# A change to a kernel

A Trainium2 kernel in raw Bass. Each change is traced through the code before it is run; then its result is given, and at the end why.

## The inputs

From the reference program:

~~~python
kernel_name = 'mk_macaron_d2_jaxref_r8_be6ae6'
~~~

The reference program's inputs, by name, type and shape:

~~~text
L0_attn_x: float32 [16, 512, 128]
L0_attn_WQ: float32 [128, 128]
L0_attn_WK: float32 [128, 128]
L0_attn_WV: float32 [128, 128]
L0_ffn_Wg: float32 [128, 8]
L0_ffn_bg: float32 [8]
L0_ffn_W1: float32 [8, 128, 512]
L0_ffn_b1: float32 [8, 512]
L0_ffn_W2: float32 [8, 512, 128]
L0_ffn_b2: float32 [8, 128]
L1_attn_W_in: float32 [512, 128]
L1_attn_conv_w1: float32 [256, 4]
L1_attn_conv_b1: float32 [256]
L1_attn_conv_w2: float32 [256, 4]
L1_attn_conv_b2: float32 [256]
L1_attn_conv_gates: float32 [2]
L1_attn_W_x: float32 [96, 256]
L1_attn_W_dt: float32 [256, 64]
L1_attn_b_dt: float32 [256]
L1_attn_A_log: float32 [256, 16]
L1_attn_D_param: float32 [256]
L1_attn_W_out: float32 [128, 256]
L1_ffn_gate_w: float32 [128, 8]
L1_ffn_w1: float32 [8, 128, 512]
L1_ffn_b1: float32 [8, 512]
L1_ffn_w2: float32 [8, 512, 128]
L1_ffn_b2: float32 [8, 128]
L1_ffn_gamma: float32 [128]
L1_ffn_beta: float32 [128]
~~~

## The kernel

This version passes the check below. Parts that the changes do not touch are left out, as marked.

~~~python
import concourse.bass as bass
from concourse import mybir
from contextlib import ExitStack
F32 = mybir.dt.float32
BF16 = mybir.dt.bfloat16
I32 = mybir.dt.int32
U32 = mybir.dt.uint32
ALU = mybir.AluOpType
ACT = mybir.ActivationFunctionType
AX = mybir.AxisListType
P = 128
BATCH, SEQ, D = 16, 512, 128
TOKENS = BATCH * SEQ
# ... lines 14 to 22 left out
BIGS, SMALLS = TOKENS * TOPK // BLOCK, EXPERTS - 1
NBLK = BIGS + SMALLS
EDGES = EXPERTS + 1
# ... lines 26 to 29 left out
SPREAD = BLOCK // P
# ... lines 31 to 41 left out
DT = INNER // P
# ... lines 43 to 46 left out
    def turn(self, i, per, turns):
        self.base, self.start, self.per, self.turns = i * per, self.n, per, turns
    def leave(self):
        assert self.n - self.start == self.per, (self.n - self.start, self.per)
        self.n = self.start + self.per * self.turns
        self.base = None
    def link(self, ins):
        ins.then_inc(self.sem, 1)
        self.n += 1
        at = self.n
        yield
        self.eng.wait_ge(self.sem, at if self.base is None else self.base + at)
    def __call__(self, ins):
        straight(self.link(ins))
def straight(*parts):
    for part in parts:
        for _ in part:
            pass
def then(*parts):
    for part in parts:
        yield from part
def weave(*parts):
    parts = list(parts)
    while parts:
        for part in list(parts):
            if next(part, parts) is parts:
                parts.remove(part)
class Between:
    def __init__(self):
        self.parts = []
    def begin(self, part):
        if next(part, self) is not self:
            self.parts.append(part)
        return part
    def end(self, part):
# ... lines 82 to 92 stand in the diff
        while self.parts:
            self.step()
class Core:
    pass
class Stage:
    def __init__(self, nc, name):
        self.nc, self.name, self.ctx, self.sems = nc, name, ExitStack(), []
    def sem(self, n):
        self.sems.append(self.nc.alloc_semaphore(f"{self.name}_{n}"))
        return self.sems[-1]
    def sb(self, n, shape, dtype=F32):
        return self.ctx.enter_context(self.nc.sbuf_tensor(f"{self.name}_{n}", shape, dtype))
    def pb(self, n, shape, dtype=F32):
        return self.ctx.enter_context(self.nc.psum_tensor(f"{self.name}_{n}", shape, dtype))
    def block(self):
        return self.ctx.enter_context(self.nc.Block())
    def __enter__(self):
        return self
    def __exit__(self, *error):
        self.ctx.__exit__(*error)
        if error[0] is None:
            self.nc.clear_and_free_semaphores(self.sems)
            self.nc.all_engine_barrier()
def rows_of(x, t, n=1):
    v = x[:, bass.ds(t, n), :]
    return v.rearrange("p a d -> p (a d)") if n == 1 else v
def sequences(eng, body, chain=None, links=0, steps=BATCH, tail=1):
    turns = (steps - 3 - tail) // 2
    for s in range(3):
        body(s, s % 2, s // 2, s == 0, False)
    with eng.Fori(0, turns) as i:
        if chain is not None:
            chain.turn(i, links, turns)
        body(i * 2 + 3, 1, i + 1, False, False)
        body(i * 2 + 4, 0, i + 2, False, False)
        if chain is not None:
            chain.leave()
    for s in range(steps - tail, steps):
        body(s, s % 2, s // 2, False, s == steps - 1)
# ... lines 132 to 149 left out
        yield from chain.link(nc.vector.scalar_tensor_tensor(out=o, in0=o, scalar=0.25, in1=o, op0=ALU.mult, op1=ALU.mult))
        yield from chain.link(nc.vector.scalar_tensor_tensor(out=v, in0=v, scalar=1.0 / D, in1=o, op0=ALU.mult, op1=ALU.add))
# ... lines 152 to 165 left out
        yield from chain.link(nc.vector.scalar_tensor_tensor(out=newton, in0=root, scalar=-0.5, in1=root, op0=ALU.mult, op1=ALU.mult))
        yield from chain.link(nc.vector.tensor_tensor(newton, newton, shifted, ALU.mult))
        yield from chain.link(nc.vector.scalar_tensor_tensor(out=rstd, in0=newton, scalar=1.5, in1=root, op0=ALU.add, op1=ALU.mult))
# ... lines 169 to 177 left out
class Router:
# ... lines 179 to 240 left out
    def dve_0(self, nc, dve, chain, s, b, turn):
        k, n = self.k, self.norm
        t0, T = self.cut(s)
        yield from n.dve_finish(nc, dve, chain, s)
        last = n.dve_scales(nc, s)
        if not self.first:
            yield from chain.link(nc.vector.scalar_tensor_tensor(out=n.back[:, 0:T], in0=n.mean[:, 0:T], scalar=-0.25, in1=n.rstd[:, 0, 0:T], op0=ALU.mult, op1=ALU.mult))
            last = nc.vector.scalar_tensor_tensor(out=n.rstd[:, 0, 0:T], in0=n.rstd[:, 0, 0:T], scalar=0.5, in1=k.ones_row[:, 0:T], op0=ALU.mult, op1=ALU.add)
        last.then_inc(n.scaled, 1)
        self.free(dve, b, turn)
        nc.vector.tensor_tensor(self.rows(s, b)[:, :, D], k.token[:, bass.ds(t0, T)], k.zeros[:, 0:T], ALU.add)
# ... lines 252 to 287 left out
    def dve_2a(self, nc, dve, chain, s, b):
        T = self.cut(s)[1]
        L, top, src = self.L[:, 0:T, :], self.top[:, 0:T], self.psL(b)[:, 0:T * EXPERTS].rearrange("p (t e) -> p t e", t=T)
        dve.wait_ge(self.scored, s + 1)
        if self.first:
            yield from chain.link(nc.vector.tensor_tensor(L, src, self.k.bg[:, :].rearrange("p (a e) -> p a e", a=1).to_broadcast([P, T, EXPERTS]), ALU.add))
            src = L
        yield from chain.link(nc.vector.tensor_reduce(top, src, AX.X, ALU.max))
        nc.vector.tensor_tensor(L, src, self.wide(top, T), ALU.subtract).then_inc(self.centred, 1)
    def act_2(self, nc, act, s):
        T = self.cut(s)[1]
        act.wait_ge(self.centred, s + 1)
        nc.scalar.activation(self.prob[:, 0:T, :], self.L[:, 0:T, :], ACT.Exp).then_inc(self.exped, 1)
    def dve_2b(self, nc, dve, chain, s, b):
        T = self.cut(s)[1]
        k, prob, work, hot, top, inv = self.k, self.prob[:, 0:T, :], self.work[:, 0:T, :], self.hot[:, 0:T, :], self.top[:, 0:T], self.inv[:, 0:T]
        rank = k.small[:, 0:EXPERTS].rearrange("p (a e) -> p a e", a=1).to_broadcast([P, T, EXPERTS])
        dve.wait_ge(self.exped, s + 1)
        for c in range(TOPK):
            h, pv = hot[:, :, c * EXPERTS:(c + 1) * EXPERTS], self.pv[:, c, 0:T]
            yield from chain.link(nc.vector.tensor_reduce(pv, prob, AX.X, ALU.max))
            yield from chain.link(nc.vector.tensor_tensor(work, prob, self.wide(pv, T), ALU.is_equal))
            yield from chain.link(nc.vector.tensor_tensor(work, work, rank, ALU.mult))
            yield from chain.link(nc.vector.tensor_reduce(top, work, AX.X, ALU.max))
            yield from chain.link(nc.vector.tensor_tensor(h, work, self.wide(top, T), ALU.is_equal))
            if c == 0:
                yield from chain.link(nc.vector.scalar_tensor_tensor(out=prob, in0=h, scalar=-4.0, in1=prob, op0=ALU.mult, op1=ALU.add))
        nc.vector.tensor_tensor(self.hot_bf[:, 0:T, :], hot, self.all4(k.small[:, SIGN:SIGN + TOPK * EXPERTS], T), ALU.mult).then_inc(self.chosen, 1)
        yield from chain.link(nc.vector.tensor_tensor(inv, self.pv[:, 0, 0:T], self.pv[:, 1, 0:T], ALU.add))
        yield from chain.link(nc.vector.reciprocal(inv, inv))
        for c in range(TOPK):
            nc.vector.scalar_tensor_tensor(out=self.rows(s, b)[:, :, D + 1 + c], in0=self.pv[:, c, 0:T], scalar=0.5, in1=inv, op0=ALU.mult, op1=ALU.mult)
    def pe_2(self, nc, pe, s, b):
        psP, W, T = self.psP(b), TOPK * EXPERTS, self.cut(s)[1]
        pe.wait_ge(self.chosen, s + 1)
        for j in range(T + 1):
            for i in range(j):
                last = nc.tensor.matmul(psP[:, j * W:(j + 1) * W], self.k.ones[:, :], self.hot_bf[:, i, :], start=(i == 0), stop=(j == T and i == T - 1))
            if j < T:
                last = nc.tensor.matmul(psP[:, j * W:(j + 1) * W], self.k.before[:, :], self.hot_bf[:, j, :], start=(j == 0), stop=True)
        last.then_inc(self.placed, 1)
    def dve_2c(self, nc, dve, chain, s, b):
        k, W, T = self.k, TOPK * EXPERTS, self.cut(s)[1]
        psP, pos, row = self.psP(b), self.pos[:, 0:T, :], self.row[:, 0:T, :]
        dve.wait_ge(self.placed, s + 1)
        yield from chain.link(nc.vector.tensor_tensor(pos, psP[:, 0:T * W].rearrange("p (t c) -> p t c", t=T), self.all4(self.run[:, :], T), ALU.add))
        nc.vector.tensor_tensor(self.run[:, :], psP[:, T * W:(T + 1) * W], self.run[:, :], ALU.add).then_inc(self.counted, 1)
        yield from chain.link(nc.vector.tensor_tensor(pos, pos, self.hot[:, 0:T, :], ALU.mult))
        yield from chain.link(nc.vector.tensor_reduce(row, pos.rearrange("p t (c e) -> p t c e", c=TOPK), AX.X, ALU.add))
        nc.vector.tensor_tensor(self.ids(s, b), row.rearrange("p t c -> p (t c)"), k.zeros[:, 0:TOPK * T], ALU.add).then_inc(self.rowed, 1)
# ... lines 338 to 343 left out
    def pool(self, pool, s, b):
        for i in range(self.copies(s)):
            self.pool_one(pool, s, b, i)
    def pool_one(self, pool, s, b, i):
        if i == 0:
            pool.wait_ge(self.rowed, s + 1)
            pool.sem_inc(self.taken, 1)
        pool.indirect_dma_start(out=self.k.xslots[:, :], out_offset=bass.IndirectOffsetOnAxis(ap=self.ids(s, b)[:, i:i + 1].bitcast(U32), axis=0),
                                in_=self.rows(s, b)[:, i // 2, :], in_offset=None, bounds_check=self.last_row, oob_is_err=False).then_inc(self.scattered[0 if self.whole else b], 16)
    def dve_tables(self, nc, dve, chain, st):
# ... lines 354 to 359 left out
        reached, part = (st.sb(f"r_{n}", [P, NBLK, 2, EDGES]) for n in ("reached", "part"))
# ... lines 361 to 403 left out
        chain(nc.vector.scalar_tensor_tensor(out=base[:, 1, 1:E + 1], in0=units[:, 0, :], scalar=float(HALF), in1=start[:, :], op0=ALU.mult, op1=ALU.add))
        chain(nc.vector.tensor_scalar(base[:, :, 1:E + 1], base[:, :, 1:E + 1], float(-DUMP), None, ALU.add))
        chain(nc.vector.tensor_tensor(row_step[:, :, :], base[:, :, 1:], base[:, :, 0:E + 1], ALU.subtract))
        chain(nc.vector.tensor_tensor(flat(part[:, :, :, :]), flat(reached[:, :, :, :]), all_blocks(row_step[:, :, :]), ALU.mult))
        chain(nc.vector.tensor_reduce(row_f[:, :], flat(part[:, :, :, :]), AX.X, ALU.add))
        chain(nc.vector.tensor_tensor(in_big[:, :], in_big[:, :], k.place[:, :], ALU.mult))
        chain(nc.vector.scalar_tensor_tensor(out=row_f[:, :], in0=in_big[:, :], scalar=float(DUMP), in1=row_f[:, :], op0=ALU.add, op1=ALU.add))
        nc.vector.tensor_copy(k.block_row[:, :], row_f[:, :])
        chain(nc.vector.tensor_tensor(flat(part[:, :, :, :]), flat(reached[:, :, :, :]), all_blocks(k.owner_step[:, :, :]), ALU.mult))
        chain(nc.vector.tensor_reduce(owner_f[:, :], flat(part[:, :, :, :]), AX.X, ALU.add))
# ... lines 414 to 474 left out
def route_stage(nc, k, name, source, first, x=None, here=(), blank=(), w=None):
    with Stage(nc, name) as st:
        st.sems.extend(here)
        psT, psL, psP = st.pb("psT", [P, 2 * SEQ_TILES * P]), st.pb("psL", [P, 2, BANK]), st.pb("psP", [P, BANK])
        R = Router(st, k, first, lambda b: psT[:, :], lambda b: psL[:, b % 2, :], lambda b: psP[:, :], STEPS)
# ... lines 480 to 484 left out
            nothing = st.sb("nothing", [P, BLOCK])
# ... lines 486 to 490 left out
        def _(dve):
# ... lines 492 to 503 left out
            straight(R.dve_0(nc, dve, chain, 0, 0, 0))
            for s in range(last + 1):
                if s < last:
                    stats(s + 1)
                straight(R.dve_2a(nc, dve, chain, s, s))
                if s < last:
                    straight(R.dve_0(nc, dve, chain, s + 1, s + 1, 0))
                straight(R.dve_2b(nc, dve, chain, s, s))
                straight(R.dve_2c(nc, dve, chain, s, s))
# ... lines 513 to 530 left out
        def _(act):
            act.preload_act_table_set("natural_log_exp_and_others")
            def head(s):
                R.norm.act_root(nc, act, s)
                if s > 0:
                    R.act_2(nc, act, s - 1)
# ... lines 537 to 542 left out
            R.act_2(nc, act, last)
# ... lines 544 to 618 left out
def load_stage(nc, k, x, here, consts, l0_bg, gate_w, gamma, beta):
    with Stage(nc, "load") as st:
# ... lines 621 to 646 left out
        def _(dve):
# ... lines 648 to 662 left out
            nc.vector.tensor_copy(k.before[:, :], raw[:, 0:P])
            nc.vector.tensor_copy(k.causal[:, :], raw[:, P:2 * P])
            nc.vector.tensor_copy(k.ident_bf[:, :], raw[:, 2 * P:3 * P])
def blocks_stage(nc, k, name, pack, down_bias, gelu, target, affine=False):
    with Stage(nc, name) as st:
# ... lines 668 to 686 left out
        parts = lambda j: 1 if isinstance(j, int) and j >= BIGS else SPREAD
        rows = lambda j: parts(j) * P
# ... lines 689 to 699 left out
        def _(sp):
            def load(j, q, waits):
# ... lines 702 to 706 left out
                sp.dma_start(xs[:, q, 0:parts(j), :], k.xslots[bass.ds(r, rows(j)), :].rearrange("(p s) d -> p s d", p=P)).then_inc(x_ready[q], 16)
# ... lines 708 to 719 left out
        def _(pool):
            last_row = pool.to_reg(NOWHERE - 1)
            def one(j, q, t):
                pool.wait_ge(y_ready, j + 1)
                pool.sem_inc(sent, 1)
                for s in range(parts(j)):
# ... lines 726 to 731 left out
        def _(pe):
            def flip_in(j, q, t):
                pe.wait_ge(x_ready[q], t * 16 + 16)
                for s in range(parts(j)):
                    last = nc.tensor.transpose(psX[:, s * P:(s + 1) * P], xs[:, q, s, 0:D], k.ident[:, :])
                last.then_inc(x_flipped, 1)
            def one(j, q, t):
# ... lines 739 to 747 left out
                for f in range(FT):
                    pe.wait_ge(h_ready, j * FT + f + 1)
                    for s in range(parts(j)):
                        last = nc.tensor.matmul(psY[:, b, s * D:(s + 1) * D], H[:, b, f, s * P:(s + 1) * P], W[:, q, HIDDEN + f * D:HIDDEN + (f + 1) * D],
                                                start=(f == 0 and s == 0), stop=(f == FT - 1 and s == parts(j) - 1))
# ... lines 753 to 768 left out
        def _(dve):
# ... lines 770 to 776 left out
            def meant(j, q, t):
                if not (isinstance(t, int) and t == 0):
                    dve.wait_ge(stored[q], scatters(q, t) * 16 if isinstance(t, int) else t * SPREAD * 16)
                b, n, middle = q % 2, parts(j), k.middle[:, bass.ds(j, 1)]
# ... lines 781 to 786 left out
            def one(j, q, t):
                b, n = q % 2, parts(j)
# ... lines 789 to 800 left out
def attention_stage(nc, k, wqkv, source):
    with Stage(nc, "att") as st:
        sem, sb, pb = st.sem, st.sb, st.pb
        w_ready, linked, normed, flipped, turned, q_summed, k_summed, v_summed, qk_ready, v_ready = map(
            sem, ("w_ready", "linked", "normed", "flipped", "turned", "q_summed", "k_summed", "v_summed", "qk_ready", "v_ready"))
# ... lines 806 to 812 left out
        hole, S, E, PT = (sb(n, [P, 2, SEQ]) for n in ("hole", "S", "E", "PT"))
# ... lines 814 to 824 left out
        R = Router(st, k, True, None, lambda b: psR[:, 0:8 * EXPERTS], lambda b: psR[:, 256:], tiles_of(pairs), ring=True)
# ... lines 826 to 829 left out
        there = lambda s: 0 <= s < BATCH
# ... lines 831 to 844 left out
        def _(pe):
# ... lines 846 to 856 left out
            def project_q(s):
                if s > 0:
                    pe.wait_ge(v_ready, s)
# ... lines 860 to 880 left out
            def weigh(s, b, i):
                t = s * ST + i
                pe.wait_ge(p_turned, t + 1)
                if i == 0:
                    pe.wait_ge(v_ready, s + 1)
# ... lines 886 to 890 left out
            def body(s, b):
                due, placing = ends.get(s - 2), ends.get(s - 3)
                for i in range(ST):
                    if i + 1 < ST:
                        scores(s, b, i + 1)
                    elif there(s + 1):
# ... lines 897 to 899 left out
                    elif there(s - 1):
# ... lines 901 to 903 left out
                    elif there(s - 1):
                        weigh(s - 1, 1 - b, i + 2)
                    if i == 0 and due is not None:
                        if there(s + 1):
                            pe.wait_ge(turned, s + 2)
                        R.pe_flip_half(nc, pe, due, due % 2, 0, psT)
                    if i == 1:
                        if due is not None:
                            if not single(due):
                                pe.wait_ge(v_ready, s + 1)
# ... lines 914 to 917 left out
                        if there(s + 1):
# ... lines 919 to 921 left out
                        if there(s + 1):
                            project_q(s + 1)
                    if i == 2:
                        if there(s + 1):
# ... lines 926 to 928 left out
                    if i == 3:
                        if due is not None and quick(due):
                            places(due)
                        if there(s + 2):
# ... lines 933 to 958 left out
        def _(act):
# ... lines 960 to 976 left out
            def project_v(s, b):
                act.wait_ge(v_summed, s + 1)
                nc.scalar.activation(V[:, b, :, :], psQ[:, :].rearrange("p (a d) -> p a d", a=4), ACT.Copy).then_inc(v_ready, 1)
# ... lines 980 to 985 left out
            def body(s, b):
                due, fresh = ends.get(s - 2), ends.get(s - 1)
                for i in range(ST):
# ... lines 989 to 996 left out
                    elif there(s - 1):
                        turn_p(s - 1, ST - 1)
                    if i == 0:
# ... lines 1000 to 1003 left out
                        if s % 2 == 0 and there(s + 2):
                            N.act_root(nc, act, group_of[s + 2])
                    if i == 1:
                        if due is not None and not single(due):
                            R.act_turn_half(nc, act, due, 1, psQ)
                        if there(s + 1):
                            project_qk(s + 1, 1 - b)
                    if i == 2:
                        if there(s + 1):
                            project_v(s + 1, 1 - b)
                        if due is not None:
                            R.act_2(nc, act, due)
                        if there(s + 2):
# ... lines 1017 to 1019 left out
                    if i == 3:
                        if there(s + 2):
# ... lines 1022 to 1037 left out
            R.act_2(nc, act, g - 1)
# ... lines 1039 to 1041 left out
            R.act_2(nc, act, g)
        @block.vector
        def _(dve):
# ... lines 1045 to 1050 left out
            def normalize(g):
                yield from N.dve_finish(nc, dve, chain, g)
                N.dve_scales(nc, g).then_inc(N.scaled, 1)
# ... lines 1054 to 1077 left out
            straight(measure(0), normalize(0), measure(1), normalize(1))
            for s in range(BATCH):
# ... lines 1080 to 1082 left out
                small.step()
                if s == 0:
                    stats = small.begin(measure(2, 3))
                elif s % 2 and there(s + 3):
                    small.begin(measure(s + 3, s + 4))
                if there(s - 1):
                    small.under(finish(s - 1, 2))
                    small.step()
                small.under(mask(s, 1))
                small.step()
                if there(s - 1):
                    small.under(finish(s - 1, 3))
                    small.step()
                if s % 2 == 0 and ahead is not None:
                    if stats is not None:
                        small.end(stats)
                    small.begin(normalize(ahead))
                if fresh is not None:
                    stats = small.begin(renormalize(fresh))
                if due is not None:
                    scoring = small.begin(R.dve_2a(nc, dve, chain, due, due % 2))
                small.under(mask(s, 2))
                small.step()
                if placing is not None and not quick(placing):
                    small.begin(R.dve_2c(nc, dve, chain, placing, placing % 2))
                if due is not None:
                    small.end(scoring)
                    choosing = small.begin(R.dve_2b(nc, dve, chain, due, due % 2))
                small.under(finish(s, 0))
                small.step()
# ... lines 1113 to 1115 left out
                small.step()
                if fresh is not None:
                    small.end(stats)
                    small.begin(R.dve_0(nc, dve, chain, fresh, fresh % 2, fresh // 2))
                if due is not None and quick(due):
                    small.begin(R.dve_2c(nc, dve, chain, due, due % 2))
                small.under(finish(s, 1))
                small.step()
            small.finish()
            s, g = BATCH - 1, len(pairs) - 1
            straight(finish(s, 2), R.dve_2a(nc, dve, chain, g - 1, (g - 1) % 2), finish(s, 3))
            weave(R.dve_2b(nc, dve, chain, g - 1, (g - 1) % 2), renormalize(g))
            weave(R.dve_2c(nc, dve, chain, g - 1, (g - 1) % 2), R.dve_0(nc, dve, chain, g, g % 2, g // 2))
            straight(R.dve_2a(nc, dve, chain, g, g % 2), R.dve_2b(nc, dve, chain, g, g % 2), R.dve_2c(nc, dve, chain, g, g % 2))
            R.dve_tables(nc, dve, chain, st)
def scan_stage(nc, k, source):
    with Stage(nc, "ssm") as st:
# ... lines 1133 to 1137 left out
        absv, soft = pre[:, 0:DT, :], pre[:, DT:, :]
        zs, xc, delta = (sb(n, [P, 2, DT, SEQ]) for n in ("zs", "xc", "delta"))
        low = sb("low", [RANK + 2 * STATES, SEQ])
        v, rest = sb("v", [P, DT, SEQ]), sb("rest", [P, DT, SEQ])
# ... lines 1142 to 1153 left out
        R = Router(st, k, False, lambda b: psR[:, :], lambda b: psR[:, 0:4 * EXPERTS], lambda b: psR[:, 256:])
        linked, setup, closed, normed, flipped, turned, fronted, emptied, z_fronted, z_done, silu_done, mixes, mixed = map(
            sem, "linked setup closed normed flipped turned fronted emptied z_fronted z_done silu_done mixes mixed".split())
        projected, low_ready, one_ready, less_ready, dt_summed, v_half, v_ready, abs_ready, u_ready, l_ready, rest_ready, sized, delta_ready, ux_ready = map(
            sem, "projected low_ready one_ready less_ready dt_summed v_half v_ready abs_ready u_ready l_ready rest_ready sized delta_ready ux_ready".split())
# ... lines 1159 to 1162 left out
        there = lambda s: 0 <= s < BATCH
# ... lines 1164 to 1171 left out
                sp.dma_start(k.bc_rows[b], low[RANK:, :]).then_inc(rows_out, 16)
                sp.wait_ge(rows_out, s * 16 + 16)
                both = k.bc_rows[b].rearrange("(a k n) t -> a k n t", a=1, k=2)
                for c in range(CHUNKS):
                    if s > 0 or c >= SLOTS:
                        sp.wait_ge(hc_ready, s * NB + (c - SLOTS + 1) * CHUNK)
                    sp.dma_start(BC[:, c % SLOTS, :, :, :], both[:, :, c * CHUNK:(c + 1) * CHUNK, :].to_broadcast([P, 2, CHUNK, SEQ])).then_inc(bc_ready[c % SLOTS], 16)
                if s + 3 < BATCH:
                    G.load(sp, s + 3)
            for s in range(3):
                G.load(sp, s)
            for s in range(BATCH):
                spread(s, s % 2)
            R.sp_pads(nc, sp, empty, cleared)
        @block.tensor
        def _(pe):
            def keep_busy(out, times, n=SEQ):
                for _ in range(times):
                    nc.tensor.matmul(out[:, 0:n], k.ident[:, :], Wtap[:, 0, 0:2, :].rearrange("p a c -> p (a c)")[:, 0:n], start=True, stop=True)
            def gather(s):
                if s >= 2:
                    pe.wait_ge(emptied, s * 4 - 2)
                G.pe(nc, pe, s, s % 2, s // 2, psR)
            def flip(s):
                pe.wait_ge(normed, s + 1)
                at_least(pe, v_ready, s)
                for j in range(ST):
                    last = nc.tensor.transpose(psA[:, j * P:(j + 1) * P], xn[:, j, :], k.ident[:, :])
                last.then_inc(flipped, 1)
            def conv(s, g, out):
                c, dt = g // DT, g % DT
                if g == 0:
                    pe.wait_ge(turned, s + 1)
                if g == 1 and s > 0:
                    pe.wait_ge(mixed, s * DT)
                    pe.wait_ge(G.taken, s + 1)
                    at_least(pe, R.centred, s - 2)
                if g >= 2 and s > 0:
                    pe.wait_ge(emptied, s * 4 + g if g == 3 else s * 4 + 1)
                for t in range(TAPS):
                    back = (TAPS - 1 - t) * (c + 1)
                    last = nc.tensor.matmul(out, Wtap[:, c, t, dt * P:(dt + 1) * P], hT[:, PAD - back:PAD - back + SEQ], start=(t == 0), stop=(t == TAPS - 1))
                last.then_inc(fronted, 1)
            def conv_z(s, dt, out):
                if s > 0:
                    pe.wait_ge(emptied if dt == 0 else z_done, s * 4 + 4 if dt == 0 else s * DT + 1)
                nc.tensor.matmul(out, Win[:, INNER + dt * P:INNER + (dt + 1) * P], hT[:, PAD:PAD + SEQ], start=True, stop=True).then_inc(z_fronted, 1)
            def mix_first(dt, out):
                pe.wait_ge(emptied, 2 * dt + 2)
                pe.wait_ge(G.taken, 2)
                nc.tensor.matmul(out[:, :], mixer[:, 0, :], pre[:, dt, :], start=True, stop=False)
                nc.tensor.matmul(out[:, :], mixer[:, 1, :], pre[:, DT + dt, :], start=False, stop=True).then_inc(mixes, 1)
            def mix(s):
                pe.wait_ge(silu_done, s)
                pe.wait_ge(z_done, s * DT + DT)
                for dt, out in enumerate((psA, psR)):
                    if dt == 1:
                        pe.wait_ge(G.taken, min(s + 2, BATCH))
                        at_least(pe, added, s - 1)
                        at_least(pe, R.counted, s - 3)
                    nc.tensor.matmul(out[:, :], mixer[:, 0, :], pre[:, dt, :], start=True, stop=False)
                    nc.tensor.matmul(out[:, :], mixer[:, 1, :], pre[:, DT + dt, :], start=False, stop=True).then_inc(mixes, 1)
            def project(s, b):
                pe.wait_ge(mixed, s * DT + DT)
                for dt in range(DT):
                    last = nc.tensor.matmul(psA[0:RANK + 2 * STATES, :], Wx[:, dt, :], xc[:, b, dt, :], start=(dt == 0), stop=(dt == DT - 1))
                last.then_inc(projected, 1)
            def steps(s, dt, out=psA):
                if dt == 0:
                    pe.wait_ge(low_ready, s + 1)
                elif s > 0:
                    pe.wait_ge(v_half, s + 1)
                nc.tensor.matmul(out[:, :], Wdt[:, dt * P:(dt + 1) * P], low[0:RANK, :], start=True, stop=True).then_inc(dt_summed, 1)
            def out(s, to=psR):
                pe.wait_ge(y_ready, s + 1)
                pe.wait_ge(G.taken, min(s + 4, BATCH))
# ... lines 1248 to 1267 left out
                pe.wait_ge(added, s + 1)
                pe.wait_ge(mixed, min(s + 3, BATCH) * DT)
                at_least(pe, R.counted, s)
                R.pe_1a(nc, pe, s, s % 2)
            def places(s):
                pe.wait_ge(added, min(s + 2, LAST))
                R.pe_2(nc, pe, s, s % 2)
            pe.wait_ge(setup, 1)
            keep_busy(psY[:, 0, :], 2)
            gather(0)
            keep_busy(psY[:, 0, :], 2)
            pe.wait_ge(G.taken, 1)
            gather(1)
            keep_busy(psY[:, 0, :], 3)
            flip(0)
            for g in (0, 2, 1):
                conv(0, g, fronts[0][g])
            mix_first(0, psA)
            conv(0, 3, fronts[0][3])
            conv_z(0, 0, fronts[1][0])
            mix_first(1, psR)
            conv_z(0, 1, fronts[1][1])
            project(0, 0)
            steps(0, 0)
            steps(0, 1, psR)
            flip(1)
            conv(1, 0, psA[:, :])
            conv(1, 1, psR[:, :])
            for s in range(BATCH):
                b = s % 2
                before, after, later, older = there(s - 1), there(s + 1), there(s + 2), there(s - 2)
                for n in range(NB):
                    if n == 0 and before:
                        total(s - 1, 1 - b, NB - 2)
                        total(s - 1, 1 - b, NB - 1)
# ... lines 1303 to 1308 stand in the diff
                        gather(s + 2)
                    if n == 1 and after:
                        conv(s + 1, 2, psA[:, :])
                    if n == 2 and before:
                        out(s - 1)
                    if n == 3 and after:
                        conv(s + 1, 3, psA[:, :])
                    if n in (4, 5) and after:
                        conv_z(s + 1, n - 4, psA[:, :])
# ... lines 1318 to 1333 stand in the diff
                    if n == 14 and later:
                        conv(s + 2, 0, psA[:, :])
                    if n == 15 and later:
                        conv(s + 2, 1, psR[:, :])
            keep_busy(psA, 1)
            total(LAST, 1, NB - 2)
            total_last()
            keep_busy(psA, 1)
            out(LAST, psA)
            places(LAST - 1)
            pe.wait_ge(h_ready, BATCH * NB)
            keep_busy(psX[:, 0, :], 6)
            logits(LAST)
            keep_busy(psX[:, 0, :], 1, SEQ // 2)
            R.pe_1b(nc, pe, LAST, 1)
            R.pe_2(nc, pe, LAST, 1)
        @block.scalar
        def _(act):
            def to_hT(s):
                act.wait_ge(flipped, s + 1)
                nc.scalar.activation(hT[:, PAD:], psA[:, :], ACT.Copy).then_inc(turned, 1)
            def empty(s, g, front):
                act.wait_ge(fronted, s * 4 + g + 1)
                at_least(act, sized, s)
                nc.scalar.activation(pre[:, g, :], front, ACT.Identity, bias=col[:, g % DT, g // DT:g // DT + 1]).then_inc(emptied, 1)
            def silu_first():
                act.preload_act_table_set("silu_and_others")
                for i, g in enumerate((0, 2, 1, 3)):
                    act.wait_ge(fronted, i + 1)
                    nc.scalar.activation(pre[:, g, :], fronts[0][g], ACT.Silu, bias=col[:, g % DT, g // DT:g // DT + 1]).then_inc(emptied, 1)
            def silu_gate():
                for dt in range(DT):
                    act.wait_ge(z_fronted, dt + 1)
                    nc.scalar.activation(zs[:, 0, dt, :], fronts[1][dt], ACT.Silu).then_inc(z_done, 1)
                act.preload_act_table_set("natural_log_exp_and_others")
            def silu(s, b, front):
# ... lines 1370 to 1373 left out
                act.wait_ge(emptied, s * 4 + 4)
# ... lines 1375 to 1386 left out
            def size(s, dt, front=psA):
                act.wait_ge(dt_summed, s * DT + dt + 1)
                nc.scalar.activation(absv[:, dt, :], front[:, :], ACT.Abs, bias=col[:, dt, 2:3]).then_inc(abs_ready, 1)
                nc.scalar.activation(v[:, dt, :], front[:, :], ACT.Relu, bias=col[:, dt, 2:3]).then_inc(v_half if dt == 0 else v_ready, 1)
            def soften(s):
                act.wait_ge(abs_ready, s * DT + DT)
                nc.scalar.activation(soft, absv, ACT.Exp, scale=-1.0).then_inc(u_ready, 1)
                act.wait_ge(u_ready, s + 1)
                nc.scalar.activation(rest[:, :, :], soft, ACT.Identity, bias=1.0).then_inc(one_ready, 1)
                act.wait_ge(one_ready, s + 1)
                nc.scalar.activation(rest[:, :, :], rest[:, :, :], ACT.Copy, bias=-1.0).then_inc(less_ready, 1)
            def lengthen(s):
                act.preload_act_table_set("natural_log")
                act.wait_ge(u_ready, s + 1)
                nc.scalar.activation(absv, soft, ACT.Ln, bias=1.0).then_inc(l_ready, 1)
                act.preload_act_table_set("natural_log_exp_and_others")
            def decay(s, b, n):
                if n == 0:
                    act.wait_ge(delta_ready, s + 1)
                at_least(act, h_ready, s * NB + n - RA + 1)
                for dt in range(DT):
                    last = nc.scalar.activation(dA[:, n % RA, dt, 1:], delta[:, b, dt, 1:], ACT.Exp, scale=A[:, dt, n:n + 1])
                last.then_inc(dA_ready, 1)
            def normal(s):
                N.act_apply(nc, act, xn, s).then_inc(normed, 1)
            act.preload_act_table_set("natural_log_exp_and_others")
            act.wait_ge(setup, 1)
            N.act_root(nc, act, 0)
            normal(0)
            to_hT(0)
            N.act_root(nc, act, 1)
            normal(1)
            silu_first()
            to_xc(0, 0)
            silu_gate()
            to_low(0)
            size(0, 0)
            size(0, 1, psR)
            soften(0)
            lengthen(0)
            to_hT(1)
            decay(0, 0, 0)
            decay(0, 0, 1)
            empty(1, 0, psA[:, :])
            decay(0, 0, 2)
            empty(1, 1, psR[:, :])
            for s in range(BATCH):
# ... lines 1434 to 1439 stand in the diff
                        decay(s + 1, 1 - b, n + 3 - NB)
                    if n == 1 and older:
                        R.act_back(nc, act, s - 2)
                    if n == 2 and after:
                        empty(s + 1, 2, psA[:, :])
                    if n == 4 and later:
                        N.act_root(nc, act, s + 2)
                    if n == 4 and after:
                        empty(s + 1, 3, psA[:, :])
                    if n == 5 and after:
                        silu(s + 1, 1 - b, (psA[:, :], psA[:, :]))
                    if n == (6 if after else 5) and before:
                        R.norm.act_root(nc, act, s - 1)
                    if n == 6 and later:
                        normal(s + 2)
                    if n == 7 and after:
# ... lines 1456 to 1478 stand in the diff
            R.act_0(nc, act, LAST, 1, LAST // 2)
            R.act_1(nc, act, LAST, 1)
            R.act_2(nc, act, LAST)
        @block.gpsimd
        def _(pool):
            def correct(s):
                pool.wait_ge(less_ready, s + 1)
# ... lines 1486 to 1496 stand in the diff
            lengthen(0)
            sum_up(0, 0)
            for s in range(BATCH):
                b, after = s % 2, there(s + 1)
                for n in range(NB if after else NB - 1):
                    pool.wait_ge(h_ready, s * NB + n + 1)
# ... lines 1503 to 1521 stand in the diff
            R.pool(pool, LAST, 1)
        @block.vector
        def _(dve):
            chain = Chain(dve, linked)
            small = Between()
            def take(s):
                G.dve_sum(nc, dve, s, psR)
            def normalize(s):
                yield from N.dve_finish(nc, dve, chain, s)
                N.dve_scales(nc, s).then_inc(N.scaled, 1)
            def weigh(s, b):
                dve.wait_ge(delta_ready, s + 1)
                at_least(dve, dBx_done, s * NB)
                nc.vector.tensor_tensor(ux[:, :, :], delta[:, b, :, :], xc[:, b, :, :], ALU.mult).then_inc(ux_ready, 1)
            def gated(s, b):
                dve.wait_ge(y_summed, s * NB + NB)
                dve.wait_ge(z_done, s * DT + DT)
                nc.vector.tensor_tensor(v[:, :, :], psY[:, :, :], zs[:, b, :, :], ALU.mult).then_inc(y_ready, 1)
            def close():
                for dt in range(DT):
                    dve.wait_ge(h_half if dt == 0 else h_ready, BATCH * NB)
                    at_least(dve, y_summed, BATCH * NB - RP)
                    nc.vector.tensor_tensor(HC[:, (NB - 1) % RP, dt, :], H[:, (NB - 1) % RH, dt, :], BC[:, (CHUNKS - 1) % SLOTS, 1, CHUNK - 1, :], ALU.mult).then_inc(closed, 1)
            def add(s, of=psR):
                dve.wait_ge(out_summed, s + 1)
                four = k.X[:, bass.ds(s * ST, ST), :]
                nc.vector.tensor_tensor(four, four, of[:, :].rearrange("p (a d) -> p a d", a=ST), ALU.add).then_inc(added, 1)
                dve.wait_ge(added, s + 1)
            def state(s, n):
                m = s * NB + n
                if n == 0:
                    dve.wait_ge(ux_ready, s + 1)
                c = n // CHUNK
                if n % CHUNK == 0:
                    dve.wait_ge(bc_ready[c % SLOTS], (s * (CHUNKS // SLOTS) + c // SLOTS + 1) * 16)
                at_least(dve, h_half, m)
                nc.vector.tensor_tensor(psX[:, 0, :], ux[:, 0, :], BC[:, c % SLOTS, 0, n % CHUNK, :], ALU.mult).then_inc(dBx_half, 1)
                small.step()
                if s == LAST and n > 3:
# ... lines 1561 to 1567 stand in the diff
                dve.wait_ge(dA_ready, m + 1)
                at_least(dve, hc_ready, m - RH + 1)
                nc.vector.tensor_tensor_scan(H[:, n % RH, 0, :], dA[:, n % RA, 0, :], psX[:, 0, :], 0.0, ALU.mult, ALU.add).then_inc(h_half, 1)
                dve.wait_ge(dBx_done, m + 1)
                nc.vector.tensor_tensor_scan(H[:, n % RH, 1, :], dA[:, n % RA, 1, :], psX[:, 1, :], 0.0, ALU.mult, ALU.add).then_inc(h_ready, 1)
            nc.vector.memset(hT[:, 0:PAD], 0.0)
            for r in range(RA):
                nc.vector.memset(dA[:, r, :, 0:1], 0.0)
            R.dve_start(nc).then_inc(setup, 1)
            dve.wait_ge(setup, 1)
            take(0)
            straight(N.dve_stats(nc, chain, 0), normalize(0))
            take(1)
            straight(N.dve_stats(nc, chain, 1), normalize(1))
            weigh(0, 0)
            for s in range(BATCH):
                b = s % 2
                before, after, later, older = there(s - 1), there(s + 1), there(s + 2), there(s - 2)
                for n in range(NB):
                    state(s, n)
                    if n == 1 and before:
                        gated(s - 1, 1 - b)
                    if n == 1 and later:
                        take(s + 2)
                        small.begin(N.dve_stats(nc, chain, s + 2))
# ... lines 1593 to 1610 stand in the diff
            small.finish()
            gated(LAST, 1)
            straight(R.dve_2c(nc, dve, chain, LAST - 1, 0))
            add(LAST, psA)
            clear_rows(nc, empty).then_inc(cleared, 1)
            straight(R.norm.dve_stats(nc, chain, LAST))
            straight(R.dve_0(nc, dve, chain, LAST, 1, LAST // 2))
            straight(R.dve_2a(nc, dve, chain, LAST, 1))
            straight(R.dve_2b(nc, dve, chain, LAST, 1))
            straight(R.dve_2c(nc, dve, chain, LAST, 1))
            R.dve_tables(nc, dve, chain, st)
def macaron_kernel(nc, x, consts, l0_pack, l1_pack, l0_b2, l1_b2, wqkv, l0_bg, l0_wg, l1_wg, gamma, beta, w_in, taps, w_x, w_dt, w_out, col, conv_gates, out):
    k = Core()
    with ExitStack() as ctx:
        sb = lambda n, s, t=F32: ctx.enter_context(nc.sbuf_tensor(n, s, t))
        k.X = sb("X", [P, TILES, D])
        k.ident = sb("ident", [P, P])
        k.ident_bf = sb("ident_bf", [P, P], BF16)
        k.before = sb("before", [P, P], BF16)
        k.causal = sb("causal", [P, P], BF16)
        k.ones = sb("ones", [P, P], BF16)
        k.small = sb("small", [P, SMALL])
        k.bg = sb("bg", [P, EXPERTS])
        k.gate_w = sb("gate_w", [P, 2, EXPERTS])
        k.gamma, k.beta = sb("gamma", [P, 1]), sb("beta", [P, 1])
        k.token, k.slot = sb("token", [P, TILES]), sb("slot", [P, SPREAD])
        k.zeros, k.ones_row, k.eps, k.eps_eps = (sb(n, [P, 4 * SEQ_TILES]) for n in ("zeros", "ones_row", "eps", "eps_eps"))
        k.pad_row = sb("pad_row", [P, EXPERTS], I32)
        k.middle = sb("middle", [P, NBLK])
        k.place, k.twice = sb("place", [P, NBLK]), sb("twice", [P, NBLK])
        k.owner_step = sb("owner_step", [P, 2, EDGES])
        k.block_row = sb("block_row", [P, NBLK], I32)
        k.owner = sb("owner", [P, NBLK], I32)
        k.Win, k.Wtap, k.diag = sb("Win", [P, 2 * INNER]), sb("Wtap", [P, 2, TAPS, INNER]), sb("diag", [P, DT, P])
        k.mixer = sb("mixer", [P, 2, P])
# ... lines 1646 to 1662 left out
def kernel(**inputs):
# ... lines 1664 to 1700 left out
    for name, v in arrays.items():
        v = np.ascontiguousarray(v)
        given[f"in_{name}"] = v
        args.append(nc.dram_tensor(f"in_{name}", v.shape, mybir.dt.from_np(v.dtype), kind="ExternalInput").ap())
    args.append(nc.dram_tensor("out", (TOKENS, D), F32, kind="ExternalOutput").ap())
    macaron_kernel(nc, *args)
    return run(nc, [given], core_ids=[0]).results[0]["out"].reshape(BATCH, SEQ, D)
~~~

## The check

Each version is built for the chip and then run in the instruction-level simulator with its race detector on. The run must end, and the outputs must be finite and agree with the reference within bounds. A version can fail by a data race, a semaphore race, a deadlock, NaN or inf, wrong values, a read of memory that it has not written, or a refusal by the build. The simulator fills memory that was never written with NaN and refuses most reads of bytes that still belong to an earlier tile.

## Change 1, to the kernel above

~~~diff
--- before.py
+++ after.py
@@ -82,11 +82,13 @@
         if part in self.parts:
             self.parts.remove(part)
             straight(part)
+    def later(self, part):
+        self.parts.append(part)
     def under(self, part):
         for _ in part:
             self.step()
-    def step(self):
-        for part in list(self.parts):
+    def step(self, newest=None):
+        for part in self.parts[-newest:] if newest else list(self.parts):
             if next(part, self) is self:
                 self.parts.remove(part)
     def finish(self):
@@ -1303,6 +1305,8 @@
                     if s == LAST and n >= 2:
                         keep_busy(psA, 1)
                         keep_busy(psA, 1, SEQ // 2)
+                    if n == 8 and after:
+                        project(s + 1, 1 - b)
                     if n >= 2:
                         total(s, b, n - 2)
                     if n == 0 and later:
@@ -1318,16 +1322,14 @@
                     if n == 7 and after:
                         mix(s + 1)
                     if n == 8 and after:
-                        project(s + 1, 1 - b)
+                        steps(s + 1, 0)
                     if n == (8 if after else 6) and older:
                         places(s - 2)
                     if n == 9 and after:
-                        steps(s + 1, 0)
-                    if n == 10 and after:
                         steps(s + 1, 1)
                     if n == (11 if after else 9) and before:
                         logits(s - 1)
-                    if n == (12 if after else 10) and before:
+                    if n == (13 if after else 10) and before:
                         R.pe_1b(nc, pe, s - 1, 1 - b)
                     if n == 12 and later:
                         flip(s + 2)
@@ -1434,6 +1436,9 @@
                 b = s % 2
                 before, after, later, older = there(s - 1), there(s + 1), there(s + 2), there(s - 2)
                 for n in range(NB):
+                    if n == 10 and after:
+                        size(s + 1, 1)
+                        soften(s + 1)
                     if n + 3 < NB:
                         decay(s, b, n + 3)
                     elif after:
@@ -1456,23 +1461,21 @@
                         to_xc(s + 1, 1 - b)
                     if n == 8 and after:
                         to_low(s + 1)
+                    if n == 9 and after:
+                        size(s + 1, 0)
                     if n == (9 if after else 7) and before:
                         R.act_rows(nc, act, s - 1, 1 - b, (s - 1) // 2)
                     if n == 10 and after:
-                        size(s + 1, 0)
-                    if n == 10 and after:
-                        size(s + 1, 1)
-                        soften(s + 1)
+                        lengthen(s + 1)
                     if n == (11 if after else 9) and before:
                         R.act_1(nc, act, s - 1, 1 - b)
-                    if n == 12 and after:
-                        lengthen(s + 1)
-                    if n == (13 if after else 11) and before:
-                        R.act_2(nc, act, s - 1)
                     if n == 12 and later:
                         to_hT(s + 2)
+                    if n == 13 and later:
                         empty(s + 2, 0, psA[:, :])
-                    if n == 13 and later:
+                    if n == (14 if after else 11) and before:
+                        R.act_2(nc, act, s - 1)
+                    if n == 15 and later:
                         empty(s + 2, 1, psR[:, :])
             R.act_back(nc, act, LAST - 1)
             R.norm.act_root(nc, act, LAST)
@@ -1486,11 +1489,11 @@
                 nc.gpsimd.tensor_tensor(rest[:, :, :], soft, rest[:, :, :], ALU.subtract).then_inc(rest_ready, 1)
             def lengthen(s):
                 pool.wait_ge(l_ready, s + 1)
+                pool.wait_ge(v_ready, s + 1)
                 pool.wait_ge(rest_ready, s + 1)
-                nc.gpsimd.tensor_tensor(rest[:, :, :], absv, rest[:, :, :], ALU.add).then_inc(sized, 1)
+                nc.gpsimd.tensor_tensor(v[:, :, :], absv, v[:, :, :], ALU.add).then_inc(sized, 1)
             def sum_up(s, b):
                 pool.wait_ge(sized, s + 1)
-                pool.wait_ge(v_ready, s + 1)
                 nc.gpsimd.tensor_tensor(delta[:, b, :, :], rest[:, :, :], v[:, :, :], ALU.add).then_inc(delta_ready, 1)
             R.pool_start(pool)
             correct(0)
@@ -1503,19 +1506,19 @@
                     pool.wait_ge(dBx_done, s * NB + n + 2)
                     at_least(pool, y_summed, s * NB + n - RP + 1)
                     nc.gpsimd.tensor_tensor(HC[:, n % RP, :, :], H[:, n % RH, :, :], BC[:, n // CHUNK % SLOTS, 1, n % CHUNK:n % CHUNK + 1, :].to_broadcast([P, DT, SEQ]), ALU.mult).then_inc(hc_ready, 1)
-                    if n < 7 and after and there(s - 3):
-                        R.pool_one(pool, s - 3, 1 - b, n + 1)
+                    if after and there(s - 3):
+                        for i in ((0, 1), (2,), (3, 4), (5,), (6,), (7,))[n] if n < 6 else ():
+                            R.pool_one(pool, s - 3, 1 - b, i)
                     if n < 4 and not after:
-                        for i in range(2 * n + 1, min(2 * n + 3, 8)):
+                        for i in (2 * n, 2 * n + 1):
                             R.pool_one(pool, s - 3, 1 - b, i)
-                    if n == (15 if after else 8) and there(s - 2):
-                        R.pool_one(pool, s - 2, b, 0)
-                    if 8 < n and not after:
+                    if n >= 8 and not after:
                         R.pool_one(pool, s - 2, b, n - 8)
+                    if n == 10 and after:
+                        correct(s + 1)
                     if n == 11 and after:
-                        correct(s + 1)
+                        lengthen(s + 1)
                     if n == 12 and after:
-                        lengthen(s + 1)
                         sum_up(s + 1, 1 - b)
             R.pool_one(pool, LAST - 2, 1, 7)
             R.pool(pool, LAST - 1, 0)
@@ -1561,7 +1564,7 @@
                     small.step()
                 at_least(dve, h_ready, m)
                 nc.vector.tensor_tensor(psX[:, 1, :], ux[:, 1, :], BC[:, c % SLOTS, 0, n % CHUNK, :], ALU.mult).then_inc(dBx_done, 1)
-                small.step()
+                small.step(newest=2)
                 if s == LAST and n > 3:
                     small.step()
                 dve.wait_ge(dBx_half, m + 1)
@@ -1593,18 +1596,18 @@
                     if n == 3 and before:
                         add(s - 1)
                         small.begin(R.norm.dve_stats(nc, chain, s - 1))
-                    if n == 4 and later:
-                        small.begin(normalize(s + 2))
                     if n == 0 and older:
                         small.begin(R.dve_2b(nc, dve, chain, s - 2, b))
-                    if n == (7 if after else 5) and before:
-                        small.begin(R.dve_0(nc, dve, chain, s - 1, 1 - b, (s - 1) // 2))
+                    if n == 4 and later:
+                        small.later(normalize(s + 2))
+                    if n == (6 if after else 5) and before:
+                        small.later(R.dve_0(nc, dve, chain, s - 1, 1 - b, (s - 1) // 2))
                     if n == (9 if after else 7) and older:
-                        small.begin(R.dve_2c(nc, dve, chain, s - 2, b))
-                    if n == (13 if after else 11) and before:
-                        small.begin(R.dve_2a(nc, dve, chain, s - 1, 1 - b))
+                        small.later(R.dve_2c(nc, dve, chain, s - 2, b))
+                    if n == (14 if after else 11) and before:
+                        small.later(R.dve_2a(nc, dve, chain, s - 1, 1 - b))
                     if n == 12 and before and not after:
-                        small.begin(R.dve_2b(nc, dve, chain, s - 1, 1 - b))
+                        small.later(R.dve_2b(nc, dve, chain, s - 1, 1 - b))
                     if n == 15 and after:
                         weigh(s + 1, 1 - b)
             close()
~~~

### Trace

1. The diff, in order.
 - `Between`: adds `later` (append without a first step) and `step(newest=None)`, which may step only the last parts.
 - PE: `project(s+1)` moves ahead of `total(s, n-2)` at n=8; `steps(.,0)` 9→8, `steps(.,1)` 10→9; `pe_1b` 12→13. Touches psA, psR, `projected`, `dt_summed`.
 - ACT: `size(.,0)` at n=9; `size(.,1)`, `soften` at the top of n=10; `lengthen` at n=10; `to_hT` stays 12; `empty(s+2,0)` 12→13; `act_2` 13→14; `empty(s+2,1)` 13→15.
 - Pool: `lengthen` adds `absv` into `v` rather than `rest`; the `v_ready` wait moves; `pool_one` is spread anew; `correct` 11→10, `lengthen` 12→11.
 - DVE: second `small.step` is `newest=2`; four `begin` become `later`; `dve_0` 7→6, `dve_2a` 13→14.

2. `step(newest=2)`: `self.parts[-2:]` is a copied slice, so removal inside the loop is safe. An empty list gives an empty slice. Every link yields after `ins.then_inc` and waits for its own count `at`. With interleaved parts a later count may be waited for first; `linked` then rises in order on one FIFO engine. Part order changes only timing of emission, provided dependencies between parts hold.

3. Does `later` delay something that must have been emitted? `dve_2c` at n=9 uses `hot` and `run` after `dve_2b(s-2)` begun at n=0. `dve_2b` has 2·5+1+2=13 links, so 14 resumptions. From n=0: `begin` takes one, then state n=1..9 gives at least nine first steps plus second steps while among the newest two. At n=1 `dve_stats(s+2)` joins, at n=3 `dve_stats(s-1)`, at n=4 `normalize(s+2)`, at n=6 `dve_0`. Second steps for `dve_2b`: n=1 and n=2,3 yes (parts are 2b, stats). From n=4 the list is 2b, stats(s-1), so 2b is still among the newest two at n=4. Resumptions through n=7: seven first steps and at least three second, with the begin: eleven. The deciding point is `chosen`, which PE `places(s-2)` awaits at n=8.

4. Does `places` at PE n=8 deadlock? `chosen` is incremented on the resumption that follows the eleventh link: twelve pulls in all. Pull 1 at n=0 begin; n=1,2,3 give pulls 2..7; n=4..8 give 8..12 even at one each. So `chosen` is emitted by DVE's first step at state n=8 at the latest. That step precedes the scan of n=8 and follows the `psX[:,0]` multiply of n=8, which needs `h_half` m, own engine, and `ux`, `BC`. PE at n=8 has already done `total(s,6)`, needing HC 6, and now sits in `places` until then. Does DVE state n=8 need PE beyond that? `at_least(hc_ready, m-RH+1)` depends on Pool, which waits `y_summed` ≥ s·NB+n-RP+1. With RP left out, HC 7 would need `total` up to 8-RP; PE has given 7. No cycle shows here.

5. `dve_2c(s-2)` appended at n=9, first pulled in state n=10: does 2b finish? Pulls 13 and 14 fall at n=9 and n=10 (or earlier); `hot` itself was last written before `chosen`. 2c waits `placed`, which `places` at PE n=8 raises. 2c then writes `pos`, `run`, `row`, `ids`, not `inv` or `pv`. 2b's tail writes `rows(s-2,b)[:, D+1+c]` before `rowed` in the worst count: pull 14 at n=10 comes in list order before 2c, because 2b stands earlier. `rowed` comes links later. Closed.

6. `ids` timing: 2c has 3 links, so 4 pulls: pulls at state n=10 (twice, as newest), n=11 and so on give `rowed` by n=11 or 12. `Pool` needs `rowed` for s-2 only in the next sequence (n=0 with s-3 indexing), or at s=LAST n≥8. For s=LAST, 2c is begun at n=7, first pulled at n=8; Pool at n=8 follows `h_ready` for n=8 and `rowed`. DVE scan n=9 needs HC through index 9-RH, ready. Whether Pool stalls to n=11 or so of DVE while DVE needs `hc_ready` depends on RH: at LAST extra `small.step` runs for n>3, so state n=8 pulls 2c three times and state n=9 finishes it. DVE scan at n=9 needs only `hc_ready` through index 9-RH; Pool has issued HC 8 first. The wait closes.

7. Pool tallies. Middle trip: (0,1),(2,),(3,4),(5,),(6,),(7,) is eight copies of s-3 by n=5. At LAST: n<4 gives 0..7 for s-3; n=8..14 gives 0..6 of s-2, and 7 follows by `pool_one(LAST-2,1,7)`. The old start at n=15 is gone, and the range for s-3 begins at 0 everywhere: s-3=0 starts at s=3. Counts match. `b` parity: s-3 has parity 1-b and s-2 parity b. Indirect scatters read `rows(s-3)`; DVE reuse in `dve_0(s-1)` at n=6 has `free`, with `scattered` waits. `dve_0(s-1)` uses the same parity slot as s-3. `free` waits for scatters of s-3, all issued by Pool n=5, requiring `h_ready` of n=5, emitted in state n=5. `later` at n=6 first pulls in state n=7, so the scan 5 and 6 stand before it. Closed against deadlock.

8. `taken` is raised in `pool_one` i==0 of s-3, formerly at the n=15 of the prior sequence. 2c(s-2) runs at n≥10 and its slot is other parity. Pool has raised `taken` for s-3 at n=0, before 2c(s-2) at n=10. The run-off calls `pool(LAST-1)` after `dve_2c(LAST-1)` following the loop. Closed.

9. `v` is written by ACT Relu in `size`, written by DVE `gated` (`v = psY*zs`), read by PE `out(s)`. Pool `lengthen(s+1)` at n=11 waits `l_ready`, `v_ready`, `rest_ready`, then writes `v`; `sum_up` waits `sized`, reads both. `v_half` covers dt 0, issued earlier on ACT, and `v_ready` comes from a later ACT instruction on a FIFO. `delta_ready` follows. `gated(s)` in the next sequence at n=1 writes `v` while `delta_ready(s+1)` was passed by `weigh` on DVE at n=15. Next `size` writes `v` after PE `out`, guarded through PE `steps`. At the start `lengthen(0)` does the same. `rest` is read by `sum_up` and rewritten by `soften` after `dt_summed`, `delta_ready` seen by decay n=0 on ACT. `flip` uses `v_ready` with `at_least(v_ready, s)` for `psA`; no Pool write concerns that. Closed.

10. `absv` and `soft` alias `pre`. `empty` waits `sized` ≥ s, which lengthen now raises after reading `absv`; `soft` was read by `correct`, before. `mix_first`/`mix` read `pre` earlier. Closed.

11. PE psA chain at n=8, 9. `mix(s+1)` fills psA, psR; `project` waits `mixed`; `steps(.,0)` waits `low_ready`, so `to_low` (ACT n=8) is awaited. `steps(.,1)` waits `v_half` s+1, meaning `size(.,0)` both reads done in ACT order (Abs before Relu). ACT `size(.,0)` at n=9 needs PE `dt_summed`. ACT's `to_low` precedes `size`. `places` on PE between steps 0 and 1 needs DVE n=8, which needs `dA` for n=8, supplied by ACT at n=5. Closed. Then psA after step 1: `flip(s+2)` at n=12 waits `v_ready` ≥ s+2 through `at_least`. `conv(s+2,0)` at n=14 waits `turned`.

12. psR: `logits(s-1)` at n=11, `pe_1b` at 13, `conv(s+2,1)` at 15 into psR waits `mixed`, `G.taken`, and `at_least(R.centred, s-2)` with its argument s+2, hence `centred` ≥ s, that is 2a of s-1. Then `dve_2a(s-1)` is appended at n=14 and pulled first in state n=15. Its links: one reduce for `first=False`, so two pulls finish: state n=15 first step, second step as newest. `centred` for s-1 is raised within state n=15. PE `conv` at n=15 waits for it; DVE state 15's scan needs `dA` 15, given by ACT at n=12. `scored` needs PE `pe_1b` at n=13, which needs `act_1` at ACT n=11. No cycle.

13. ACT `act_2(s-1)` at n=14 waits `centred` s: raised in DVE state 15. ACT reaches n=14 having issued `decay(s+1,.,1)` at n=14 top, needing `delta_ready(s+2)` already at n=13: `sum_up(s+1)` on Pool n=12, following `h_ready` 12. DVE states 13 to 15 need `dA` only through 15. ACT then `empty(s+2,1)` at n=15 waits `fronted` from PE conv. `prob` is then read in `dve_2b` at the next n=0 with `exped`. Pool's n=12 also waits `dBx_done` n+2=13's multiply. Closed.

14. Does ACT n=13 `decay(s+1,0)` with `at_least(h_ready, ...)` cycle with Pool `lengthen` at n=11? Pool n=11 needs `l_ready` from ACT n=10. ACT n=10's top `size(.,1)` needs PE n=9, which first does `total(s,7)` needing HC 7. DVE proceeds on `dA` through n=12 issued by ACT n=9, so Pool n=10's `correct` waits `less_ready` from ACT n=10. `size` precedes `decay(s,13)`, so DVE may run only to 12. PE n=9 needs nothing past that. Closed.

15. `normalize(s+2)` by `later` at n=4, 2 pulls or more from n=5; ACT `normal(s+2)` at n=6 waits `scaled`, ACT `act_root(s+2)` at n=4 waits stats. `dve_stats(s+2)` begun at n=1 gets as many second steps as before: it is within the newest two until it ends at n=3. If its stats end after `normalize` starts, order could break, but `dve_finish` awaits the ACT root, which awaits the stats; a stats part not emitted would deadlock since DVE waits inside `dve_finish`. Stats pulls: n=1 begin, two each at n=2,3: five, which finish its four links before normalize's first pull. The old form gave `begin` at n=4 after the same five pulls. Similarly `stats(s-1)` begun at n=3: pulls 1, then n=4 two, n=5 two, which finish it before `dve_0`, with `normalize` sharing the newest two with it at n=5. `act_root(s-1)` is awaited by ACT at n=6; DVE continues on `dA` through 8 already issued at n=5 (n=9 at n=6 top). Closed.

16. Forecast. No fault follows from the printed lines. The riskiest new access is Pool's in-place write of `v`, closed by `pool.wait_ge(v_ready, s + 1)` before it and `sized` after it. Residual risk lies in the left-out norm and `free` lines and the DVE part orderings.

Verdict before the run: it passes the check (chance of passing: 66 in 100).

### Result

The version failed with a data race.

~~~text
PsumBankConflict: PSUM bank conflict (core 0): PE WRITE(ssm_psR) and the earlier Activation READ(ssm_psR) both use PSUM bank 5, partitions 0-31, and nothing orders them: the earlier instruction is Activation instruction #2492 and engine PE is only synchronized with Activation instructions through #2489.
Prior Instruction I-17634 : ACT Activation wait:S[ssm_sized]>=15 out=[dt.float32@ssm_pre_set+512:[[2048, 128], [1, 512]]] in=[dt.float32@ssm_psR_set:[[512, 128], [1, 512]], dt.float32@col_set+20:[[40, 128], [1, 1]], 1, 0] func=ActivationFunctionType.Identity  update:S[ssm_emptied]++1
Current Instruction I-15586 :  PE Matmult wait:S[ssm_t_taken]>=16 out=[dt.float32@ssm_psR_set:[[512, 128], [1, 128]]] in=[dt.float32@Wout_set:[[256, 128], [1, 128]], dt.float32@ssm_v_set:[[1024, 128], [1, 128]]] start_tensor_calc=True stop_tensor_calc=False tile_size=(128, 128) tile_position=(0, 0) 
~~~

## Trying a fix

Activation's wait `sized`>=15 and output `ssm_pre_set+512` name `empty(15, 1)`, which reads psR. PE's write from `Wout` and `v`, after the wait `taken`>=16, is `out(13)` in trip 14, n=2. Change 1 moved `empty(s + 2, 1)` from n=13 to n=15, so in trip 13 it now follows `decay(14, 1, 2)`. `gated(13)` runs after state 1 of trip 14 and needs only `decay` 1; hence `y_ready` no longer covers the read. In earlier trips `gather(s + 2)` at n=0 waits for `emptied` 4(s+2)-2, which counts it. Trip 14 has no gather, and `conv(15, 2)` waits only for 61, while `empty(15, 1)` raises 62. PE needs 62 before `out(13)`. `conv` at n=1 can supply it in place: 4s+2 equals the gather's count in every other trip.

~~~diff
--- before.py
+++ after.py
@@ -1210,5 +1210,5 @@
                     at_least(pe, R.centred, s - 2)
                 if g >= 2 and s > 0:
-                    pe.wait_ge(emptied, s * 4 + g if g == 3 else s * 4 + 1)
+                    pe.wait_ge(emptied, s * 4 + g)
                 for t in range(TAPS):
                     back = (TAPS - 1 - t) * (c + 1)
~~~

For g=2 the wait becomes 62 in trip 14, so `out(13)` follows the psR read; g=3 keeps its count. Other trips already waited for the same count at the gather. No cycle is visible: `empty(15, 1)` needs `conv(15, 1)`, which PE issued in trip 13, and `sized` 15, raised by Pool at n=11. A second fault, hidden in the moved Router parts or left-out lines, is the remaining risk. Chance of passing: 83 in 100.

The patched version passed the check.

The run confirms that waiting for 62 closes the reported conflict and uncovers no second fault in this check; the patched version was not run on a chip. The patch cures the fault. It gives up no part of the change and adds order only in trip 14. One name is wrong: "it now follows `decay(14, 1, 2)`". Trip 13 has `1 - b` = 0, so the call is `decay(14, 0, 2)`.

## Why change 1 failed

Before the change, `empty(s + 2, 1, psR[:, :])` stood at n=13, ahead of the second decay of the next sequence on the same ACT queue. A DVE state needed that decay before `gated` could raise `y_ready`, so the wait in `out` covered the read indirectly.

The rule comes from the message and the Trainium skill's page on PSUM: a TensorE write meeting a ScalarE read in one bank and quadrant raises an error and can return wrong data. A run of the failing version on a chip could therefore end in that error or in wrong data if the two overlap; none was made.

The trace in hindsight. No step asked what keeps `empty(s + 2, 1, psR[:, :])` ahead of the next PE write to `psR`. Step 1 listed the move "13→15". Step 12 followed `psR` only up to the conv that fills the bank, and step 13 checked only that the `empty` waits for `fronted`, then wrote "Closed". It was assumed that the read stays ordered wherever it sits in the ACT queue.

The printed code showed otherwise, so step 16's "No fault follows from the printed lines" was false. Listing PE's writes to `psR` after trip 13 leads to `out(s - 1)`, and `if n == 0 and later:` shows that the gather's wait has dropped out by then.

Step 16 named the Pool write of `v` as the riskiest access; the message does not touch it. Step 1 miscounts without effect: five `begin` calls become `later`, not four, the fifth being `dve_2b` at n=12 of the last trip. Step 6 miscounts without effect: at `LAST` with n > 3 `state` holds four steps, so state n=8 pulls `dve_2c` four times, not three, and finishes it there.

To carry over. When a PSUM read moves later in an engine's queue, recount which semaphore value proves it done before the next writer of that bank. Include the closing trips, where a conditional stage such as `gather(s + 2)` drops out along with its wait.
